# A change to a kernel

A Trainium2 kernel in raw Bass. Each change is traced through the code before it is run; then its result is given, and at the end why.

## The kernel

This version passes the check below. Parts that the changes do not touch are left out, as marked.

~~~python
from contextlib import ExitStack
import numpy as np
import concourse.bass as bass
import concourse.mybir as mybir
from concourse.alu_op_type import AluOpType as ALU
F32, F32R, BF16 = mybir.dt.float32, mybir.dt.float32r, mybir.dt.bfloat16
I32, U32 = mybir.dt.int32, mybir.dt.uint32
ACT = mybir.ActivationFunctionType
AX = mybir.AxisListType.X
P = 128
B, S, D, H = 8, 256, 128, 16
QT = S // P
T = B * S
TT = T // P
# ... lines 15 to 17 left out
G = H // HB
M1 = H // 2
E, TOPK = 8, 2
# ... lines 21 to 24 left out
NA, NB_, NS = 5, 10, 9
ND = NA + NB_
NU = ND + NS
WORDS = 2 + 5
REGION = T + P
ROWS = E * REGION + 2 * P
PAY = D + 1
NOWHERE = 5000
EPS = 1e-5
# ... lines 34 to 40 stand in the diff
LEAD = 6
SC1 = float(DK1) ** -0.5
_c = {}
_n = 0
for _name, _w in (("ident", P), ("cq", 1), ("ck", 1), ("part1", 1), ("part2", 1), ("one8", E),
                  ("choice", E), ("region", E), ("lots", T // P), ("order", NU), ("step", NU), ("wholes", T // (2 * P)), ("dest", TT * TOPK)):
# ... lines 47 to 86 left out
def program(nc, a, out):
    xs = [nc.dram_tensor(f"dispatch{n}", (ROWS, PAY), F32, kind="Internal").ap() for n in range(2)]
    yc = [nc.dram_tensor(f"results{n}", (TOPK * T, D), F32, kind="Internal").ap() for n in range(2)]
    with ExitStack() as ctx:
        def sb(name, shape, dt=F32):
            return ctx.enter_context(nc.sbuf_tensor(name, shape, dt))
        ps = ctx.enter_context(nc.psum_tensor("ps", [P, 8, 512], F32))
        x_sb = sb("x_sb", [P, TT, D])
        cf = sb("cf", [P, CF])
        cbi = sb("cbi", [P, CB // 2], I32)
        cb = cbi[:, :].bitcast(BF16)
        wv0 = sb("wv0", [P, D])
        wr = sb("wr", [P, 2, E])
        wo1 = sb("wo1", [P, M1, D])
        b1t = sb("b1t", [P, E, C0])
# ... lines 102 to 107 stand in the diff
        work = sb("work", [P, 17408])
# ... lines 109 to 115 stand in the diff
        var = sb("var", [P, 2, TT])
        rsq = sb("rsq", [P, 2, TT])
        minus_half = sb("minus_half", [P, TT])
        xn = sb("xn", [P, 2, QT, D])
        wts = sb("wts", [P, 2, TT, TOPK])
        top = sb("top", [P, TT, 8])
        topi = sb("topi", [P, QT, 8], U32)
# ... lines 123 to 138 left out
        skip = sb("skip", [1, 2, E])
        whichp = sb("whichp", [1, 4 * WORDS])
# ... lines 141 to 147 stand in the diff
        att0 = sb("att0", [P, QT, H, DK0])
        chib = sb("chib", [P, 2, S], F32R)
# ... lines 150 to 158 left out
        ident = cst("ident")
# ... lines 160 to 179 left out
        ot0 = work[:, 14848:16896].rearrange("p (r g n) -> p r g n", r=2, g=G)
# ... lines 181 to 188 left out
        xt = sb("xt", [P, 4, 2, PAY])
        ex = sb("ex", [P, 2, 2 * P])
        ht = sb("ht", [P, 2, C0, 2 * P])
        sg = sb("sg", [P, 2, C1, 2 * P])
        ye = sb("ye", [P, 4, 2, D])
# ... lines 194 to 200 stand in the diff
        twice = dict(ctx_hi=B, ctx_split=B, ln_stats0=0, ln_stats1=4 * B, rs_chain0=0, rs_chain1=B, rs_ready0=0, rs_ready1=B, xn_ready=B, xt_psum=B, x_hi=B, x_split=B,
# ... lines 202 to 208 stand in the diff
            twice.update({f"xe_in{k}": 16 * len(range(k, NU, 4)), f"we_in{k}": 16 * len(range(k, NU, 4)), f"es_out{k}": 16 * sum(1 + (u < ND) for u in range(k, NU, 4))})
        s = {n: ctx.enter_context(nc.semaphore(n)) for n in [*once, *twice]}
        def after(l, name, count):
            return s[name], count + l * twice[name]
        block = ctx.enter_context(nc.Block())
        def settle(eng):
            eng.sem_inc(s[{nc.sync: "passed_sp", nc.vector: "passed_ve"}.get(eng, "passed_po")], 1)
        def no(b):
            return 2 * b[0] + b[1]
        def par(b):
            return b[1] % 2
# ... lines 220 to 235 left out
        def pipeline(prologue, body, epilogue):
            prologue()
            for k in range(B):
                body((0, k), k < B - 1, k > 0)
# ... lines 240 to 255 stand in the diff
        def batches(body):
            for k in range(-1, B - 1):
# ... lines 258 to 274 left out
        def _(sp):
# ... lines 276 to 278 left out
            sp.dma_start(ct[:, 0, :], a["ctxT"][:, 0:S]).then_inc(s["ctx_in0"], 16)
            sp.dma_start(cbi[:, :], a["cb"]).then_inc(s["cb_ready"], 16)
            sp.dma_start(wv0[:, :], a["wv0"]).then_inc(s["wv_in"], 16)
            sp.dma_start(ct[:, 1, :], a["ctxT"][:, S:2 * S]).then_inc(s["ctx_in1"], 16)
            sp.dma_start(x_sb[:, 4:TT, :], a["x"][4 * P:T, :].rearrange("(t p) d -> p t d", p=P)).then_inc(s["xb_in"], 16)
            sp.dma_start(wr[:, 0, :], a["wr0"]).then_inc(s["wr_in"], 16)
            sp.dma_start(wr[:, 1, :], a["wr1"]).then_inc(s["wr_in"], 16)
# ... lines 286 to 295 stand in the diff
                if l == 0:
                    sp.wait_ge(s["v_psum"], no(c) - 2)
                    sp.wait_ge(s["ctx_split"], no(c))
                else:
# ... lines 300 to 307 stand in the diff
            def tile(l, t, words):
                k, n = t % 4, lanes(t)
                if t >= 4:
                    sp.wait_ge(*after(l, "e_x", t - 3))
                    sp.wait_ge(*after(l, "e_dst", t - 3))
                row = sp.value_load(tile_row[0:1, l, t:t + 1], min_val=0, max_val=ROWS - 2 * P)
                src = xs[l][bass.ds(row, n * P), :].rearrange("(t p) d -> p t d", p=P)
# ... lines 315 to 320 left out
                src = a["wgu" if l else "w1"][:, bass.ds(expert(words[-1], t) * m, m)]
# ... lines 322 to 335 stand in the diff
                for k in range(2):
                    sp.wait_ge(*after(l, f"sent{k}", 16 * QT * TOPK * B // 2))
                for t in range(NA, NU):
# ... lines 339 to 346 left out
            def all_out(l):
                for k in range(4):
                    sp.wait_ge(*after(l, f"es_out{k}", outs(NU - 4 + k)))
# ... lines 350 to 357 left out
            sp.dma_start(w_dn[:, 0:E * C1 * D], a["wd"]).then_inc(s["wd_in"], 16)
# ... lines 359 to 369 left out
        def _(pe):
# ... lines 371 to 378 left out
            def project0(c, u):
# ... lines 380 to 394 left out
                for gi in range(2):
# ... lines 396 to 399 left out
                    mm = pe.matmul(o, sel[:, g * P:(g + 1) * P], maskb[:, no(c), :], start=False, stop=True)
                mm.then_inc(s["qk_psum"], 1)
            def values0(c, free):
                pe.wait_ge(*free)
                for t in range(QT):
                    o = ps[:, 5, t * P:(t + 1) * P]
                    pe.matmul(o, ct[:, ring(0, c), t * P:(t + 1) * P], wv0[:, :], start=True, stop=False)
                    mm = pe.matmul(o, cstb("ones"), cstb("bv"), start=False, stop=True)
                mm.then_inc(s["v_psum"], 1)
            def scores0(b, r):
# ... lines 410 to 418 left out
                for t in range(QT):
                    if ahead(b, 0):
                        for e in range(2):
                            g, j = divmod(2 * r + e, HB)
                            rows = slice(32 * j, 32 * j + 32)
                            mk = pe.matmul(ps[:, 2 + e, t * S:(t + 1) * S], kb[rows, par(b), g, t * P:(t + 1) * P],
                                           qb[rows, par(b), g, :], start=True, stop=True)
                    if ahead(c, 0):
                        for e in range(2):
                            g, j = divmod((2 * q + e) ^ 2, HB)
                            rows = slice(32 * j, 32 * j + 32)
                            mq = pe.matmul(ps[:, e, t * S:(t + 1) * S], qb[rows, par(c), g, t * P:(t + 1) * P],
                                           kb[rows, par(c), g, :], start=True, stop=True)
# ... lines 432 to 435 left out
            def transpose_max(c, gp):
                pe.wait_ge(s["a_max"], R0 * no(c) + 4 * gp + 4)
# ... lines 438 to 456 stand in the diff
            def untranspose0(b, o0=6):
                pe.wait_ge(*after(0, "pv_evac", 2 * no(b) + 2))
                for t in range(QT):
                    for g in range(G):
                        tr = pe.transpose(ps[:, o0 + t, g * P:(g + 1) * P], ot0[:, par(b), g, t * P:(t + 1) * P], ident)
                tr.then_inc(s["ot_psum"], 1)
            def transpose_t2(l, b, free):
                if free:
# ... lines 465 to 478 stand in the diff
                mm.then_inc(s["lg_psum"], 1)
            def prefix(l, b, free):
                if free:
                    pe.wait_ge(*free)
                pe.wait_ge(*after(l, "hots_done", no(b) + 1))
                if l == 0 and no(b) == 0:
# ... lines 485 to 491 stand in the diff
                mm = pe.matmul(at[:, E:QT * E], ones, hots[:, 0, :], start=False, stop=True, skip_group_check=True)
                if no(b) >= B - 3:
                    o = at[:, QT * E:(QT + 1) * E]
                    pe.matmul(o, ones, seen[:, par(b), :], start=False, stop=False, skip_group_check=True)
                    for t in range(QT):
                        mm = pe.matmul(o, ones, hots[:, t, :], start=False, stop=(t == QT - 1), skip_group_check=True)
                mm.then_inc(s["pfx_psum"], 1)
            pe.wait_ge(s["consts_in"], 16)
            def body0(b):
                c, c2, d, d2 = off(b, 1), off(b, 2), off(b, -1), off(b, -2)
# ... lines 502 to 515 left out
                if here:
                    if behind2:
                        pe.wait_ge(*after(0, "hp_done", no(d2) + 1))
# ... lines 519 to 527 left out
                if has2:
                    if behind:
                        free = (s["o_mul"], no(d) + 1)
                    else:
                        free = (s["qm_ready"], 2 * no(b) + 2) if here else None
# ... lines 533 to 547 left out
            def last0(b):
                d, d2 = off(b, -1), off(b, -2)
# ... lines 550 to 556 left out
                pe.wait_ge(*after(0, "hp_done", no(d2) + 1))
# ... lines 558 to 567 left out
                transpose_t2(0, d, (s["o_mul"], no(d) + 1))
# ... lines 569 to 592 stand in the diff
            chosen = []
            def tile_in(l, t):
                if first_in_word(t):
                    pe.wait_ge(s["table_ready"], tables(l, t))
                    words.append(word_of(pe, l, t))
                chosen.append(expert(words[-1], t))
                pe.wait_ge(*after(l, f"xe_in{t % 4}", 16 * (t // 4 + 1)))
                if t:
                    pe.wait_ge(*after(l, "e_xt", t))
                for k in range(lanes(t)):
                    tr = pe.transpose(ps[:, 0, k * P:(k + 1) * P], xt[:, t % 4, k, 0:D], ident)
                tr.then_inc(s["e_x"], 1)
            def up(l, u, half_, c, bank, c0):
                n, ff = lanes(u) * P, F1 if l else F0
                f = min(P, ff - c * P)
                w = w_up[:, u % 4, half_ * ff + c * P:half_ * ff + c * P + f]
                return pe.matmul(ps[0:f, bank, c0:c0 + n], w, ex[:, u % 2, 0:n], start=True, stop=True)
# ... lines 610 to 622 stand in the diff
                    up(l, u, 0, 1, a0, S)
                    up(l, u, 0, 2, a0 + 1, 0)
                    up(l, u, 1, 2, a0 + 1, S)
                    up(l, u, 1, 0, a0 + 2, 0)
                    mm = up(l, u, 1, 1, a0 + 2, S)
                mm.then_inc(s["e_h"], 1)
            def tile_down(l, u):
                cc, ff = (C1, F1) if l else (C0, F0)
                if u == 0:
                    pe.wait_ge(s["wd_in" if l else "w2_in"], 16)
                pe.wait_ge(*after(l, "e_htev", u + 1))
                if l == 0:
                    pe.wait_ge(*after(l, "e_hta", u + 1))
                if u:
                    pe.wait_ge(*after(l, "e_yev", u))
                e = chosen[NU * l + u]
# ... lines 639 to 649 stand in the diff
                    if t <= NU:
                        tile_up(l, t - 1)
                    if t >= NA + 2:
                        tile_down(l, t - 2)
            words = []
            transpose_x(0, (0, 0), None)
            pe.wait_ge(s["cb_ready"], 16)
            pe.wait_ge(s["wqk_split"], 1)
            pe.wait_ge(s["mask_ready"], 1)
            pe.wait_ge(s["mask_ones"], 1)
            pe.wait_ge(s["bias_ready"], 1)
# ... lines 661 to 667 left out
            def project1(c, u, bank=7):
# ... lines 669 to 673 left out
                for k in range(2):
                    for n, (i, j) in enumerate(((0, 0), (1, 0), (0, 1))):
                        mm = pe.matmul(ps[:, bank, k * S:(k + 1) * S], w1p[:, w, i, (mm_ + k) * P:(mm_ + k + 1) * P],
                                       hl[:, par(c), w, j, :], start=(n == 0), stop=(n == 2))
                mm.then_inc(s["qk_psum"], 1)
            def project1_after(c, u, free, bank=7):
                if free:
                    pe.wait_ge(*free)
                project1(c, u, bank)
            def values1(c, n, free, bank=7):
                t, hf = divmod(n, 2)
                if free:
                    pe.wait_ge(*free)
                for k, (i, j) in enumerate(((0, 0), (1, 0), (0, 1))):
                    mm = pe.matmul(ps[:, bank, :], hl[:, par(c), 1, i, t * P:(t + 1) * P], w1p[:, 2, j, hf * 512:(hf + 1) * 512],
# ... lines 689 to 844 left out
        def _(act):
# ... lines 846 to 848 left out
            def x_high(l, c):
                act.wait_ge(*after(l, "xt_psum", no(c) + 1))
                act.activation(hl[:, par(c), 0, 0, :], m[:, 0:S], ACT.Copy).then_inc(s["x_hi"], 1)
# ... lines 852 to 857 left out
            def values_out0(c):
                act.wait_ge(*after(0, "v_psum", no(c) + 1))
                need(act, *after(0, "pv_psum", 4 * (no(c) - 1)))
                if no(c) == 0:
                    act.wait_ge(s["v0_ready"], 1)
                act.activation(v0[:, par(c), :, :, 0:DK0], ps[:, 5, 0:S].rearrange("p (t h n) -> p t h n", t=QT, h=H),
                               ACT.Copy).then_inc(s["v_evac"], 1)
            def exps0(b, r):
# ... lines 866 to 868 left out
                h = (H * no(b) + 2 * r) % PT
# ... lines 870 to 881 stand in the diff
            act.wait_ge(s["wqk_in"], 16)
            act.activation(wqk[:, :, 0, :], stage[:, 0, :].rearrange("p (w n) -> p w n", w=2), ACT.Copy).then_inc(s["wqk_hi"], 1)
            act.wait_ge(s["mask_in"], 16)
            act.wait_ge(s["mask_clear"], 1)
            act.activation(maskb[0:H, :, :], maskraw, ACT.Copy).then_inc(s["mask_ready"], 1)
# ... lines 887 to 908 left out
            def last0(b):
                d = off(b, -1)
                for r in range(R0):
# ... lines 912 to 916 left out
                    if r == 5:
# ... lines 918 to 934 stand in the diff
            def copy_x(l, t):
                n = lanes(t) * P
                act.wait_ge(*after(l, "e_x", t + 1))
                if t >= 2:
                    act.wait_ge(*after(l, "e_h", t - 1))
                act.activation(ex[:, t % 2, 0:n], ps[:, 0, 0:n], ACT.Copy).then_inc(s["e_xt"], 1)
            def relu(u):
                n = lanes(u) * P
                if first_in_word(u):
                    act.wait_ge(s["table_ready"], tables(0, u))
                    words.append(word_of(act, 0, u))
                chosen.append(expert(words[-1], u))
                act.wait_ge(*after(0, "e_h", u + 1))
# ... lines 948 to 954 stand in the diff
                n, r = lanes(u) * P, u % 2
                act.wait_ge(*after(1, "e_h", u + 1))
                if u >= 2:
                    act.wait_ge(*after(1, "e_htev", u - 1))
# ... lines 959 to 967 left out
            def weights_high(w):
                act.wait_ge(s[f"w1p_in{w % 2}"], 16 * (w // 2 + 1))
                act.activation(w1p[:, w, 0, :], stage[:, w % 2, :], ACT.Copy).then_inc(s["wl_hi"], 1)
# ... lines 971 to 977 left out
            def qk_out(c, u, bank=7):
                act.wait_ge(*after(1, "qk_psum", 8 * no(c) + u + 1))
                dst = (qt1 if u // 4 else kt1)[:, par(c), 2 * (u % 4):2 * (u % 4) + 2, :]
                act.activation(dst, ps[:, bank, :].rearrange("p (k n) -> p k n", k=2), ACT.Copy).then_inc(s["qk_ready"], 1)
            def v_out(c, n, bank=7):
                t, hf = divmod(n, 2)
                act.wait_ge(*after(1, "v_psum", 4 * no(c) + n + 1))
                act.activation(v1[:, par(c), t, hf * 512:(hf + 1) * 512], ps[:, bank, :], ACT.Copy).then_inc(s["v1_evac"], 1)
            def exps1(b, pp, first):
# ... lines 987 to 991 left out
                for e in range(2):
                    bk = ps[:, 2 * (pp % 2) + e, :]
                    for t, cols in ((0, slice(0, P)), (1, slice(P, 3 * P))):
                        ac = act.activation(p1[:, pp % 2, e, cols], bk[:, cols], ACT.Exp, scale=SC1,
# ... lines 996 to 1071 left out
        def _(ve):
# ... lines 1073 to 1104 left out
            def norm_out(l, b):
                if no(b) >= 2:
                    ve.wait_ge(*after(l, f"sent{par(b)}", 16 * QT * TOPK * half(b)))
                normalise(l, b, 1, lambda t: pay[:, par(b), t, 0, 0:D], "pay_ready", after(l, "rs_ready1", no(b) + 1))
            def x_low(l, c):
                ve.wait_ge(*after(l, "x_hi", no(c) + 1))
                ve.tensor_tensor(hl[:, par(c), 0, 1, :], m[:, 0:S], hl[:, par(c), 0, 0, :], ALU.subtract).then_inc(s["x_split"], 1)
            def qk0(c, u):
                w, gp = 1 - u % 2, u // 2
                ve.wait_ge(s["qk_chi"], 4 * no(c) + u + 1)
                dst = (kb if w else qb)[:, par(c), 2 * gp:2 * gp + 2, :].rearrange("p g n -> p (g n)")
                ve.tensor_tensor(dst, ps[:, BANK0[u], :], base0[u % 2], ALU.subtract).then_inc(s["qk_ready"], 1)
# ... lines 1117 to 1129 left out
            def attend0(b, parts=(0, 1, 2)):
# ... lines 1131 to 1136 left out
                if 1 in parts:
                    ve.wait_ge(s["o_rec"], n)
                    ve.tensor_tensor(att0[:, :, :, :], o[:, :, :, 0:DK0], rec0[:, :, :, None].broadcast_to([P, QT, H, DK0]),
# ... lines 1140 to 1144 left out
            def choose(l, b, parts=range(4)):
                n = no(b)
# ... lines 1147 to 1157 stand in the diff
                                     cst("choice")[:, None, :].broadcast_to([P, QT * TOPK, E]),
                                     topi[:, :, 0:TOPK, None].broadcast_to([P, QT, TOPK, E]),
# ... lines 1160 to 1164 left out
            def weight_gap(l):
                ve.wait_ge(*after(l, "top_done", 2 * B))
                ve.tensor_tensor(dlt[:, :], top[:, :, 1], top[:, :, 0], ALU.subtract).then_inc(s["diff_done"], 1)
# ... lines 1168 to 1176 left out
            def place(l, b, parts=(0, 1)):
                n = no(b)
                if 0 in parts:
# ... lines 1180 to 1188 stand in the diff
                    ve.wait_ge(*after(l, "hp_done", n + 1))
# ... lines 1190 to 1196 stand in the diff
                steps[l] += 1
                op.then_inc(s["table"], 1)
                ve.wait_ge(*after(l, "table", steps[l]))
            def wide(ap, n):
                return ap[:, None, :].broadcast_to([1, n, E])
            def pack_words(l, at, w):
# ... lines 1203 to 1209 left out
                ve.tensor_copy(tile_e[:, l, w], packf[:, w]).then_inc(s["table_ready"], 1)
                ve.wait_ge(s["table_ready"], tables(l, at))
            def first_table(l, part):
                n, order = NA, cst("order")[one, 0:NA, None].broadcast_to([1, NA, E])
                if part == 0:
                    step(l, ve.tensor_tensor(wholes[:, :, :], cnt[:, :, None].broadcast_to([1, E, 8]),
                                             cst("wholes")[one, None, :].broadcast_to([1, E, 8]), ALU.is_ge))
                    step(l, ve.tensor_reduce(dbl[:, :], wholes[:, :, :], AX, ALU.add))
                    step(l, ve.tensor_tensor_scan(ends[:, 2, 1:E + 1], cst("one8")[one, :], dbl[:, :], 0.0, ALU.mult, ALU.add))
                    step(l, ve.tensor_scalar(ends[:, 2, 1:E + 1], ends[:, 2, 1:E + 1], float(NA), None, ALU.min))
                    step(l, ve.tensor_tensor(taken[:, 0, 0:E], ends[:, 2, 1:E + 1], ends[:, 2, 0:E], ALU.subtract))
                    step(l, ve.tensor_scalar(skip[:, 0, :], taken[:, 0, 0:E], -2.0 * P, float(REGION), ALU.mult, ALU.add))
                else:
                    step(l, ve.tensor_tensor(past[:, 0:n, :], order, wide(ends[:, 2, 1:E + 1], n), ALU.is_ge))
                    step(l, ve.tensor_tensor(pastn[:, 0:n, :], past[:, 0:n, :], wide(skip[:, 0, :], n), ALU.mult))
                    step(l, ve.tensor_reduce(which[0], past[:, 0:n, :], AX, ALU.add))
                    step(l, ve.tensor_reduce(before[:, 0:n], pastn[:, 0:n, :], AX, ALU.add))
                    step(l, ve.tensor_tensor(tile_row[:, l, 0:n], cst("step")[one, 0:n], before[:, 0:n], ALU.add))
                    pack_words(l, 0, slice(0, 2))
# ... lines 1229 to 1233 left out
                    ve.tensor_reduce(ntl[:, :], lots[:, :, :], AX, ALU.add).then_inc(s["table"], 1)
# ... lines 1235 to 1259 left out
                    ve.tensor_reduce(which[1], past[:, NA:NU, :], AX, ALU.add).then_inc(s["table"], 1)
                    steps[l] += 1
                    step(l, ve.tensor_reduce(before[:, NA:NU], pastn[:, NA:NU, :], AX, ALU.add))
                    ve.tensor_scalar(which[1], which[1], float(E - 1), None, ALU.min).then_inc(s["table"], 1)
# ... lines 1264 to 1281 left out
            def body0(b):
                c, c2, d, d2 = off(b, 1), off(b, 2), off(b, -1), off(b, -2)
# ... lines 1284 to 1311 left out
            def last0(b):
                d, d2 = off(b, -1), off(b, -2)
                row_max(*leader(b, 0))
                choose(0, d2)
# ... lines 1316 to 1348 stand in the diff
            def relu(u):
                n = lanes(u) * P
                if first_in_word(u):
                    words.append(word_of(ve, 0, u))
                chosen.append(expert(words[-1], u))
                ve.wait_ge(*after(0, "e_h", u + 1))
# ... lines 1355 to 1361 stand in the diff
                n, r = lanes(u) * P, u % 2
# ... lines 1363 to 1366 left out
                ve.tensor_tensor(ht[:, r, 0:2, 0:n], sg[:, r, 0:2, 0:n],
                                 ps[:, a0 + 2, :].rearrange("p (c n) -> p c n", c=2)[:, :, 0:n], ALU.mult)
                ve.tensor_tensor(ht[0:F1 - 2 * P, r, 2, 0:n], sg[0:F1 - 2 * P, r, 2, 0:n],
# ... lines 1370 to 1376 stand in the diff
                if l == 0:
                    b2 = b2_bc[:, None, bass.ds(chosen[u] * D, D)].broadcast_to([P, n, D])
                    ve.tensor_tensor(ye[:, u % 4, 0:n, :], y, b2, ALU.add).then_inc(s["e_yev"], 1)
                else:
                    ve.tensor_copy(ye[:, u % 4, 0:n, :], y).then_inc(s["e_yev"], 1)
# ... lines 1382 to 1385 left out
            ve.wait_ge(s["mask_clear"], 1)
            ve.memset(maskb[split3, :, :], 1.0).then_inc(s["mask_ones"], 1)
# ... lines 1388 to 1394 left out
            ve.wait_ge(s["cb_ready"], 16)
# ... lines 1396 to 1542 left out
            for q in range(4):
# ... lines 1544 to 1550 left out
                        ve.wait_ge(s["fin_one"], q + 1)
# ... lines 1552 to 1565 stand in the diff
                po.wait_ge(*after(l, "ctx_hi", no(c) + 1))
                po.tensor_tensor(hl[:, par(c), 1, 1, :], ct[:, ring(l, c), :], hl[:, par(c), 1, 0, :], ALU.subtract).then_inc(s["ctx_split"], 1)
            def inverse_root(l, c, z):
                at = slice(QT * no(c), QT * no(c) + QT)
                v, y, ch = var[:, z, at], rstd[:, z, at], f"rs_chain{z}"
                po.wait_ge(*after(l, f"ln_stats{z}", 4 * no(c) + 4))
                po.tensor_scalar(v, mv[:, z, at, 1], EPS, None, ALU.add).then_inc(s[ch], 1)
                po.wait_ge(*after(l, ch, no(c) + 1))
                po.tensor_tensor(y, v, minus_half[:, 0:QT], ALU.pow).then_inc(s[f"rs_ready{z}"], 1)
            def roots0(k, lo, hi):
                v, y = var[:, 0, lo:hi], rstd[:, 0, lo:hi]
                po.wait_ge(s["ln0_stats"], 2 * hi)
                po.tensor_scalar(v, mv[:, 0, lo:hi, 1], EPS, None, ALU.add).then_inc(s["rs0_var"], 1)
                po.wait_ge(s["rs0_var"], k)
                po.tensor_tensor(y, v, minus_half[:, lo:hi], ALU.pow).then_inc(s["rs0_ready"], 1)
# ... lines 1581 to 1598 left out
            def count_seen(l, b):
                if no(b) == B - 1:
                    return
                po.wait_ge(*after(l, "hots_done", no(b) + 1))
                if no(b):
                    po.wait_ge(*after(l, "pfx_psum", no(b)))
                po.tensor_tensor(seent[:, :], seen[:, par(b), :], hots[:, 0, :], ALU.add).then_inc(s["seen_done"], 1)
                po.wait_ge(*after(l, "seen_done", 2 * no(b) + 1))
                po.tensor_tensor(seen[:, 1 - par(b), :], seent[:, :], hots[:, 1, :], ALU.add).then_inc(s["seen_done"], 1)
            po.wait_ge(s["v0_clear"], 1)
            po.memset(v0[:, :, :, :, DK0], 1.0).then_inc(s["v0_ready"], 1)
# ... lines 1610 to 1612 left out
            po.wait_ge(s["consts_in"], 16)
# ... lines 1614 to 1619 stand in the diff
                    po.tensor_copy(pay[:, par(b), t, :, D].bitcast(U32), dest[:, QT * no(b) + t, :]).then_inc(s["pay_dest"], 1)
                po.tensor_copy(pay[:, par(b), :, 1, 0:D], pay[:, par(b), :, 0, 0:D]).then_inc(s["pay_copy"], 1)
            def send_one(l, b, t, ch):
                if t == 0 and ch == 0:
# ... lines 1624 to 1631 stand in the diff
            def send(l, b):
                for t in range(QT):
                    for ch in range(TOPK):
                        send_one(l, b, t, ch)
# ... lines 1636 to 1639 left out
            def place0(b):
                count_seen(0, b)
                send(0, b)
            def body0(b):
                d, d2, c2, c3 = off(b, -1), off(b, -2), off(b, 2), off(b, 3)
# ... lines 1645 to 1651 left out
                if ahead(b, 3):
                    if no(c3) == 2:
                        roots0(2, 4, TT)
# ... lines 1655 to 1674 stand in the diff
                po.wait_ge(*after(l, f"xe_in{k}", 16 * (t // 4 + 1)))
                if t >= 8:
                    po.wait_ge(*after(l, f"es_out{k}", outs(t - 8)))
                po.tensor_copy(dsti[:, t % 8, 0:n], xt[:, k, 0:n, D].bitcast(U32)).then_inc(s["e_dst"], 1)
            def send_y(l, u):
                k = u % 4
                po.wait_ge(*after(l, "e_dst", u + 1))
                po.wait_ge(*after(l, "e_yev", u + 1))
# ... lines 1683 to 1694 stand in the diff
                if u in (9, 10):
                    context_split(1, (0, u - 9))
            def norm1(b, pp):
# ... lines 1698 to 1700 left out
                po.tensor_tensor(p1[:, r, :, 0:P], p1[:, r, :, 0:P], rc1[:, r, :, 0:1].broadcast_to([P, 2, P]), ALU.mult)
                po.tensor_tensor(p1[:, r, :, P:3 * P], p1[:, r, :, P:3 * P], rc1[:, r, :, 1:2].broadcast_to([P, 2, 2 * P]),
                                 ALU.mult).then_inc(s["s_norm"], 1)
            def body1(b, more, behind):
                d2 = off(b, -2)
# ... lines 1706 to 1722 left out
            inverse_root(1, (0, 1), 0)
# ... lines 1724 to 1730 stand in the diff
            send(1, (0, 6))
# ... lines 1732 to 1734 left out
            for t in range(4):
                slots_of(1, t)
            for u in range(NU):
# ... lines 1738 to 1742 left out
def kernel(**inputs):
# ... lines 1744 to 1749 left out
    for w, n in ((0, "q"), (1, "k")):
        for h in range(H):
            g, j = divmod(h, HB)
            for r in range(3):
                rows = slice(32 * j + DK0 * r, 32 * j + DK0 * (r + 1))
# ... lines 1755 to 1762 left out
    up = np.stack([v["L1_ffn_Wg"], v["L1_ffn_Wu"]], 2)
# ... lines 1764 to 1790 left out
~~~

## The check

Each version is built for the chip and then run in the instruction-level simulator with its race detector on. The run must end, and the outputs must be finite and agree with the reference within bounds. A version can fail by a data race, a semaphore race, a deadlock, NaN or inf, wrong values, a read of memory that it has not written, or a refusal by the build. The simulator fills memory that was never written with NaN and refuses most reads of bytes that still belong to an earlier tile.

## Change 1, to the kernel above

~~~diff
--- before.py
+++ after.py
@@ -34,7 +34,7 @@
 MASKED0 = float(2 ** 30)
 MASKED1 = 1e30
 BANK0 = (5, 4, 4, 5)
-HBANK = ((1, 4), (5, 6))
+HBANK = ((1, 4), (2, 3))
 SC0 = float(DK0) ** -0.5
 PT = 5 * HB
 R0 = H // 2
@@ -102,6 +102,7 @@
         stage = sb("stage", [P, 2, 1024])
         w_up = sb("w_up", [P, 4, 2 * F1])
         w_dn = sb("w_dn", [P, E * C0 * D])
+        blank = w_up[:, :, :].rearrange("p r n -> p (r n)")[:, 0:REGION // P * PAY]
         ra = sb("ra", [P, 3 * 2 * H * DK1], F32R)
         hl = sb("hl", [P, 2, 2, 2, S], F32R)
         ct = sb("ct", [P, 3, S])
@@ -109,7 +110,6 @@
         pay = sb("pay", [P, 2, QT, TOPK, PAY])
         xnt = sb("xnt", [P, S])
         ybuf = sb("ybuf", [P, 2, TOPK, QT, D])
-        blank = sb("blank", [P, PAY])
         bn6 = sb("bn6", [P, TT, 6])
         mv = sb("mv", [P, 2, TT, 2])
         rstd = sb("rstd", [P, 2, TT])
@@ -141,7 +141,6 @@
         which = [whichp[:, 0:NA], whichp[:, 8:8 + NU - NA]]
         packf = sb("packf", [1, WORDS])
         before = sb("before", [1, NU])
-        ends_i = sb("ends_i", [1, 2, E], I32)
         tile_e = sb("tile_e", [1, 2, WORDS], I32)
         tile_row = sb("tile_row", [1, 2, NU], I32)
         rec0 = sb("rec0", [P, QT, H])
@@ -194,7 +193,7 @@
         yfin = work[:, 8192:12288].rearrange("p (c t d) -> p c t d", c=TOPK, t=TT)
         once = """consts_in bias_in xa_in xb_in wv_in wr_in wo_in b1_in b2_in mask_in
             wqk_in wqk_hi wqk_split w2_in wd_in
-            cb_ready mask_clear mask_ones mask_ready half_set v0_clear v0_ready bias_chain bias_ready blank_set blank_ready slots_blank0 slots_blank1
+            cb_ready mask_clear mask_ones mask_ready half_set v0_clear v0_ready bias_chain bias_ready blank_set slots_blank0 slots_blank1
             qk_chi v_evac a_psum a_max mt_psum qm_ready b_psum b_exp ot_psum o_rec o_mul mx_clear seen_set
             s_psum s_max s_nb s_exp s_rec s_norm pt_psum pt_evac v1_evac op_psum wl_hi wl_split fin_in0 fin_in1 fin_in2 fin_in3 fin_one fin_sum out_done
             ctx_in0 ctx_in1 ctx_in2 w1p_in0 w1p_in1 passed_sp passed_ve passed_po ln0_stats rs0_ready ve_chain rs0_var""".split()
@@ -202,7 +201,7 @@
                      qk_psum=4 * B, qk_ready=4 * B, v_psum=B, pv_psum=4 * B, pv_evac=2 * B, x_add=B,
                      pay_ready=B, pay_dest=2 * B, pay_copy=B, t2_psum=B, t2_evac=B, lg_psum=B, top_done=2 * B, idx_done=2 * B,
                      hot_done=B, hots_done=B, seen_done=2 * (B - 1), diff_done=1, exp_done=1, wts_den=1, wts_one=1, wts_done=1, pfx_psum=B,
-                     hp_done=B, slot_ready=B, sent0=256, sent1=256, table=42, table_ready=2, ends_ready=1,
+                     hp_done=B, slot_ready=B, sent0=256, sent1=256, table=42, table_ready=2,
                      e_x=NU, e_xt=NU, e_h=NU, e_hs=0,
                      e_htev=NU, e_hta=NU, e_y=NU, e_yev=NU, e_dst=NU, comb_one=B, comb=B, y_in0=128, y_in1=128)
         for k in range(4):
@@ -240,16 +239,14 @@
             epilogue((0, B - 1))
         def ahead(b, d):
             return not isinstance(b[0], int) or 0 <= no(b) + d < B
-        def lg_at(l, b):
-            if l == 0:
-                return ps[:, 3 if no(b) == B - 1 else 7, 0:QT * E]
-            return ps[:, 2, 3 * P:3 * P + QT * E]
-        def pfx_at(l, b):
-            if l == 0:
-                return ps[:, 3 if no(b) == B - 1 else 7, S:S + (QT + 1) * E]
-            return ps[:, 0, 3 * P:3 * P + (QT + 1) * E]
-        def t2_at(l, b):
-            return ps[:, 2 if l == 0 and no(b) == B - 1 else 7, 0:S]
+        def lg_at(l):
+            return ps[:, 2, 3 * P:3 * P + QT * E] if l else ps[:, 7, 0:QT * E]
+        def pfx_at(l):
+            return ps[:, 0, 3 * P:3 * P + (QT + 1) * E] if l else ps[:, 7, S:S + (QT + 1) * E]
+        def h_banks(u):
+            return HBANK[0] if u < NA else HBANK[u % 2]
+        def y_bank(l, u):
+            return 5 if l == 0 and u < NA else 7
         def need(eng, sem, count):
             if count > 0:
                 eng.wait_ge(sem, count)
@@ -286,10 +283,6 @@
             sp.dma_start(b1t[:, :, :], a["b1t"]).then_inc(s["b1_in"], 16)
             sp.dma_start(b2_bc[:, :], a["b2"].to_broadcast([P, E * D])).then_inc(s["b2_in"], 16)
             sp.dma_start(wo1[:, :, :], a["wo1"]).then_inc(s["wo_in"], 16)
-            sp.wait_ge(s["blank_ready"], 1)
-            for l in range(2):
-                for k in range(2):
-                    sp.dma_start(xs[l][ROWS - (2 - k) * P:ROWS - (1 - k) * P, :], blank[:, :]).then_inc(s[f"slots_blank{l}"], 16)
             sp.dma_start(ct[:, 2, :], a["ctxT"][:, 2 * S:3 * S]).then_inc(s["ctx_in2"], 16)
             sp.dma_start(w_dn[:, :], a["w2"]).then_inc(s["w2_in"], 16)
             def context(l, c):
@@ -300,8 +293,19 @@
                     sp.wait_ge(*after(1, "ctx_split", no(c) - 2))
                 src = a["ctxT"][:, no(c) * S:(no(c) + 1) * S]
                 sp.dma_start(ct[:, ring(l, c), :], src).then_inc(s[f"ctx_in{ring(l, c)}"], 16)
+            def clear(l, lo, hi):
+                for e in range(lo, hi):
+                    n = REGION if e < E else 2 * P
+                    dst = xs[l][e * REGION:e * REGION + n, :].rearrange("(p n) d -> p (n d)", p=P)
+                    sp.dma_start(dst, blank[:, 0:n // P * PAY]).then_inc(s[f"slots_blank{l}"], 16)
+            sp.wait_ge(s["blank_set"], 2)
+            clear(0, 0, 5)
             for k in range(3, B):
                 context(0, (0, k))
+                if k == 3:
+                    clear(0, 5, E + 1)
+                else:
+                    clear(1, 2 * k - 8, 2 * k - 6 + (k == B - 1))
             sp.wait_ge(s["wqk_split"], 1)
             for w in range(2):
                 sp.dma_start(stage[:, w, :], a["w1p"][:, w * 1024:(w + 1) * 1024]).then_inc(s[f"w1p_in{w}"], 16)
@@ -322,14 +326,12 @@
                 sp.dma_start(w_up[:, k, 0:m], src).then_inc(s[f"we_in{k}"], 16)
             def tiles(l):
                 words = []
-                sp.wait_ge(*after(l, "ends_ready", 1))
-                for e in range(E):
-                    row = sp.value_load(ends_i[0:1, l, e:e + 1], min_val=e * REGION, max_val=e * REGION + T - 2 * S)
-                    dst = xs[l][bass.ds(row, 5 * P), :].rearrange("(t p) d -> p t d", p=P)
-                    sp.dma_start(dst, blank[:, None, :].broadcast_to([P, 5, PAY])).then_inc(s[f"slots_blank{l}"], 16)
                 sp.wait_ge(s["table_ready"], tables(l, 0))
                 for k in range(2):
                     sp.wait_ge(*after(l, f"sent{k}", 16 * QT * TOPK * (B - 2) // 2))
+                if l == 0:
+                    for k in range(2):
+                        sp.wait_ge(s[f"slots_blank{k}"], 16 * (E + 1))
                 for t in range(NA):
                     tile(l, t, words)
                 sp.wait_ge(s["table_ready"], tables(l, NA))
@@ -438,19 +440,17 @@
                 for t in range(QT):
                     tr = pe.transpose(m[:, t * P:(t + 1) * P], mx0[:, gp, t, :], ident)
                 tr.then_inc(s["mt_psum"], 1)
-            def out_bank(b, hf):
-                return 6
             def mix0(b, g):
                 pe.wait_ge(s["b_exp"], R0 * no(b) + 2 * (g + 1))
                 if g == 0:
                     pe.wait_ge(s["v_evac"], no(b) + 1)
                     need(pe, s["o_mul"], no(b))
-                if g % 2 == 0 and out_bank(b, g // 2) == 6:
+                if g % 2 == 0:
                     need(pe, *after(0, "pv_evac", 2 * no(b) + g // 2))
                 for t in range(QT):
                     for j in range(HB):
                         h = HB * g + j
-                        mm = pe.matmul(ps[32 * j:32 * j + 32, out_bank(b, g // 2), (g % 2) * S:(g % 2 + 1) * S],
+                        mm = pe.matmul(ps[32 * j:32 * j + 32, 6, (g % 2) * S:(g % 2 + 1) * S],
                                        v0[:, par(b), t, h, :], pt0[:, (H * no(b) + h) % PT, t * S:(t + 1) * S],
                                        start=(t == 0), stop=(t == QT - 1), skip_group_check=True)
                 mm.then_inc(s["pv_psum"], 1)
@@ -465,14 +465,14 @@
                     pe.wait_ge(*free)
                 pe.wait_ge(*after(l, "pay_ready", no(b) + 1))
                 for t in range(QT):
-                    tr = pe.transpose(t2_at(l, b)[:, t * P:(t + 1) * P], pay[:, par(b), t, 0, 0:D], ident)
+                    tr = pe.transpose(m[:, t * P:(t + 1) * P], pay[:, par(b), t, 0, 0:D], ident)
                 tr.then_inc(s["t2_psum"], 1)
             def logits(l, b, free):
                 if free:
                     pe.wait_ge(*free)
                 pe.wait_ge(*after(l, "t2_evac", no(b) + 1))
                 for t in range(QT):
-                    o = lg_at(l, b)[:, t * E:(t + 1) * E]
+                    o = lg_at(l)[:, t * E:(t + 1) * E]
                     mm = pe.matmul(o, xnt[:, t * P:(t + 1) * P], wr[:, l, :], start=True, stop=bool(l), skip_group_check=True)
                     if l == 0:
                         mm = pe.matmul(o, cstb("ones"), cstb("br"), start=False, stop=True, skip_group_check=True)
@@ -485,7 +485,7 @@
                     pe.wait_ge(s["seen_set"], 1)
                 pe.wait_ge(*after(l, "seen_done", 2 * no(b)))
                 tri, ones = cstb("tri"), cstb("ones")
-                at = pfx_at(l, b)
+                at = pfx_at(l)
                 pe.matmul(at[:, 0:QT * E], ones, seen[:, par(b), None, :].broadcast_to([P, QT, E]), start=True, stop=False,
                           skip_group_check=True)
                 pe.matmul(at[:, 0:QT * E], tri, hots[:, :, :], start=False, stop=True, skip_group_check=True)
@@ -569,24 +569,24 @@
                 scores0(b, 7)
                 tile_in(0, 0)
                 logits(0, d, None)
+                tile_up(0, 0)
                 mix0(b, 3)
+                prefix(0, d, after(0, "idx_done", 2 * no(d) + 2))
                 tile_in(0, 1)
-                tile_up(0, 0)
-                prefix(0, d, after(0, "idx_done", 2 * no(d) + 2))
                 untranspose0(b, 2)
+                tile_up(0, 1)
+                tile_down(0, 0)
                 tile_in(0, 2)
-                tile_up(0, 1)
                 pe.wait_ge(*after(0, "hp_done", no(d) + 1))
-                tile_down(0, 0)
                 transpose_t2(0, b, (s["o_mul"], no(b) + 1))
-                tile_in(0, 3)
+                logits(0, b, None)
                 tile_up(0, 2)
-                logits(0, b, None)
                 tile_down(0, 1)
                 prefix(0, b, after(0, "idx_done", 2 * no(b) + 2))
-                tile_in(0, 4)
+                tile_in(0, 3)
                 tile_up(0, 3)
                 tile_down(0, 2)
+                tile_in(0, 4)
                 tile_up(0, 4)
                 tile_down(0, 3)
                 tile_down(0, 4)
@@ -610,13 +610,16 @@
             def tile_up(l, u):
                 pe.wait_ge(*after(l, "e_xt", u + 1))
                 pe.wait_ge(*after(l, f"we_in{u % 4}", 16 * (u // 4 + 1)))
-                if u >= 2:
+                if l == 0:
+                    free = u if u <= NA else u - 1
+                    if free:
+                        pe.wait_ge(*after(l, "e_htev", free))
+                        pe.wait_ge(*after(l, "e_hta", free))
+                elif u >= 2:
                     pe.wait_ge(*after(l, "e_htev", u - 1))
-                    if l == 0:
-                        pe.wait_ge(*after(l, "e_hta", u - 1))
                 if l == 0:
                     for c in range(C0):
-                        mm = up(l, u, 0, c, HBANK[u % 2][c // 2], (c % 2) * S)
+                        mm = up(l, u, 0, c, h_banks(u)[c // 2], (c % 2) * S)
                 else:
                     a0 = 1 + 3 * (u % 2)
                     up(l, u, 0, 0, a0, 0)
@@ -639,11 +642,12 @@
                 for k in range(lanes(u)):
                     for c in range(cc):
                         f = min(P, ff - c * P)
-                        mm = pe.matmul(ps[:, 7, k * P:(k + 1) * P], ht[0:f, u % 2, c, k * P:(k + 1) * P],
+                        mm = pe.matmul(ps[:, y_bank(l, u), k * P:(k + 1) * P], ht[0:f, u % 2, c, k * P:(k + 1) * P],
                                        w_dn[0:f, bass.ds(e * (cc * D) + c * D, D)], start=(c == 0), stop=(c == cc - 1))
                 mm.then_inc(s["e_y"], 1)
             def later_tiles(l):
                 tile_in(l, NA)
+                pe.wait_ge(*after(l, "hp_done", B))
                 for t in range(NA + 1, NU + 2):
                     if t < NU:
                         tile_in(l, t)
@@ -870,12 +874,11 @@
                 act.activation(pt0[:, h:h + 2, :], ps[:, 2:4, :], ACT.Exp, scale=SC0).then_inc(s["b_exp"], 1)
             def take_out0(b, hf):
                 act.wait_ge(*after(0, "pv_psum", 4 * no(b) + 2 * hf + 2))
-                bank = 6
-                act.activation(ot0[:, par(b), 2 * hf:2 * hf + 2, :], ps[:, bank, :].rearrange("p (g n) -> p g n", g=2),
+                act.activation(ot0[:, par(b), 2 * hf:2 * hf + 2, :], ps[:, 6, :].rearrange("p (g n) -> p g n", g=2),
                                ACT.Copy).then_inc(s["pv_evac"], 1)
             def t2_out(l, b):
                 act.wait_ge(*after(l, "t2_psum", no(b) + 1))
-                act.activation(xnt[:, :], t2_at(l, b), ACT.Copy).then_inc(s["t2_evac"], 1)
+                act.activation(xnt[:, :], m[:, 0:S], ACT.Copy).then_inc(s["t2_evac"], 1)
             def weight_exp(l):
                 act.wait_ge(*after(l, "diff_done", 1))
                 act.activation(edl[:, :], dlt[:, :], ACT.Exp).then_inc(s["exp_done"], 1)
@@ -918,17 +921,16 @@
                         take_out0(b, 0)
                     if r == 6:
                         t2_out(0, d)
-                copy_x(0, 0)
+                relu(0)
                 take_out0(b, 1)
                 copy_x(0, 1)
-                relu(0)
+                relu(1)
                 copy_x(0, 2)
-                relu(1)
                 t2_out(0, b)
+                relu(2)
                 copy_x(0, 3)
-                relu(2)
+                relu(3)
                 copy_x(0, 4)
-                relu(3)
                 relu(4)
                 weight_exp(0)
             words, chosen = [], []
@@ -948,7 +950,7 @@
                 if u >= 2:
                     act.wait_ge(*after(0, "e_y", u - 1))
                 for c in range(2):
-                    ac = act.activation(ht[:, u % 2, 2 + c, 0:n], ps[:, HBANK[u % 2][1], c * S:c * S + n], ACT.Relu,
+                    ac = act.activation(ht[:, u % 2, 2 + c, 0:n], ps[:, h_banks(u)[1], c * S:c * S + n], ACT.Relu,
                                         bias=b1t[:, bass.ds(chosen[u], 1), 2 + c])
                 ac.then_inc(s["e_hta"], 1)
             def silu(u):
@@ -1147,11 +1149,11 @@
                 if 0 in parts:
                     ve.wait_ge(*after(l, "lg_psum", n + 1))
                     for t in range(QT):
-                        ve.max(top[:, QT * n + t, :], lg_at(l, b)[:, t * E:(t + 1) * E]).then_inc(s["top_done"], 1)
+                        ve.max(top[:, QT * n + t, :], lg_at(l)[:, t * E:(t + 1) * E]).then_inc(s["top_done"], 1)
                 if 1 in parts:
                     ve.wait_ge(*after(l, "top_done", 2 * n + 2))
                     for t in range(QT):
-                        ve.max_index(topi[:, t, :], top[:, QT * n + t, :], lg_at(l, b)[:, t * E:(t + 1) * E]).then_inc(s["idx_done"], 1)
+                        ve.max_index(topi[:, t, :], top[:, QT * n + t, :], lg_at(l)[:, t * E:(t + 1) * E]).then_inc(s["idx_done"], 1)
                 if 2 in parts:
                     ve.wait_ge(*after(l, "idx_done", 2 * n + 2))
                     ve.tensor_tensor(hot[:, :, :, :].rearrange("p t c e -> p (t c) e"),
@@ -1180,9 +1182,7 @@
                     ve.wait_ge(*after(l, "pfx_psum", n + 1))
                     if n in (B - 3, B - 1):
                         step(l, ve.tensor_tensor(cnt[:, :], totals(l, b), cst("region")[one, :], ALU.subtract))
-                    if n == B - 3:
-                        ve.tensor_copy(ends_i[:, l, :], totals(l, b)).then_inc(s["ends_ready"], 1)
-                    pos = pfx_at(l, b)[:, 0:QT * E].rearrange("p (t e) -> p t e", t=QT)
+                    pos = pfx_at(l)[:, 0:QT * E].rearrange("p (t e) -> p t e", t=QT)
                     ve.tensor_tensor(hp[:, :, :, :], hot[:, :, :, :], pos[:, :, None, :].broadcast_to([P, QT, TOPK, E]),
                                      ALU.mult).then_inc(s["hp_done"], 1)
                 if 1 in parts:
@@ -1190,7 +1190,7 @@
                     with nc.allow_low_precision(reason="slots are whole numbers"):
                         ve.tensor_reduce(sloti[:, par(b), :, :], hp[:, :, :, :], AX, ALU.add).then_inc(s["slot_ready"], 1)
             def totals(l, b):
-                return pfx_at(l, b)[0:1, QT * E:(QT + 1) * E]
+                return pfx_at(l)[0:1, QT * E:(QT + 1) * E]
             one = slice(0, 1)
             steps = [0, 0]
             def step(l, op):
@@ -1316,33 +1316,35 @@
                 row_max(*leader(b, 1))
                 place(0, d2)
                 place_max(b, 1)
+                first_table(0, 0)
+                first_table(0, 1)
                 attend0(d, (0, 1))
                 added0(d)
                 stats(0, d, 1)
                 norm_out(0, d)
-                first_table(0, 0)
-                first_table(0, 1)
+                ve.wait_ge(s["e_x"], 1)
+                ve.tensor_copy(ex[:, 0, :], ps[:, 0, 0:S]).then_inc(s["e_xt"], 1)
                 choose(0, d)
                 relu(0)
                 place(0, d)
                 attend0(b, (0, 1))
                 added0(b)
                 stats(0, b, 1)
+                take_y(0, 0)
+                norm_out(0, b)
                 relu(1)
-                norm_out(0, b)
-                take_y(0, 0)
-                relu(2)
                 choose(0, b)
                 take_y(0, 1)
+                relu(2)
                 place(0, b)
                 weight_gap(0)
                 later_table(0, 0)
+                take_y(0, 2)
                 relu(3)
-                take_y(0, 2)
                 later_table(0, 1)
                 later_table(0, 2)
+                take_y(0, 3)
                 relu(4)
-                take_y(0, 3)
                 weigh(0)
                 take_y(0, 4)
             words, chosen = [], []
@@ -1355,7 +1357,7 @@
                 if u >= 2:
                     ve.wait_ge(*after(0, "e_y", u - 1))
                 for c in range(2):
-                    op = ve.tensor_scalar(ht[:, u % 2, c, 0:n], ps[:, HBANK[u % 2][0], c * S:c * S + n],
+                    op = ve.tensor_scalar(ht[:, u % 2, c, 0:n], ps[:, h_banks(u)[0], c * S:c * S + n],
                                           b1t[:, bass.ds(chosen[u], 1), c], 0.0, ALU.add, ALU.max)
                 op.then_inc(s["e_htev"], 1)
             def gate(u):
@@ -1370,7 +1372,7 @@
                                  ps[0:F1 - 2 * P, a0 + 1, S:S + n], ALU.mult).then_inc(s["e_htev"], 1)
             def take_y(l, u):
                 n = lanes(u)
-                y = ps[:, 7, 0:n * D].rearrange("p (t d) -> p t d", t=n)
+                y = ps[:, y_bank(l, u), 0:n * D].rearrange("p (t d) -> p t d", t=n)
                 ve.wait_ge(*after(l, "e_y", u + 1))
                 if u >= 4:
                     ve.wait_ge(*after(l, f"es_out{u % 4}", outs(u - 4)))
@@ -1552,14 +1554,10 @@
                 op.then_inc(s["fin_sum"], 1)
         @block.gpsimd
         def _(po):
-            po.memset(blank[:, 0:D], 0.0).then_inc(s["blank_set"], 1)
-            po.memset(blank[:, D:PAY].bitcast(I32), NOWHERE).then_inc(s["blank_set"], 1)
             po.memset(minus_half[:, :], -0.5).then_inc(s["half_set"], 1)
-            po.wait_ge(s["blank_set"], 2)
             po.wait_ge(s["half_set"], 1)
             po.memset(v0[:, :, :, :, :].rearrange("p r t h n -> p (r t h n)"), 0.0).then_inc(s["v0_clear"], 1)
             po.memset(work[:, 13312:14336], 0.0).then_inc(s["mask_clear"], 1)
-            po.sem_inc(s["blank_ready"], 1)
             def context_split(l, c):
                 po.wait_ge(s[f"ctx_in{ring(l, c)}"], loads(l, c))
                 po.tensor_copy(hl[:, par(c), 1, 0, :], ct[:, ring(l, c), :]).then_inc(s["ctx_hi"], 1)
@@ -1614,6 +1612,9 @@
             po.tensor_scalar(seen[:, 0, :], cst("region"), 1.0 / P, None, ALU.mult).then_inc(s["seen_set"], 1)
             context_split(0, (0, 1))
             norm_in0((0, 1))
+            rows = blank[:, :].rearrange("p (n d) -> p n d", d=PAY)
+            po.memset(rows[:, :, 0:D], 0.0).then_inc(s["blank_set"], 1)
+            po.memset(rows[:, :, D].bitcast(I32), NOWHERE).then_inc(s["blank_set"], 1)
             def pack(l, b):
                 po.wait_ge(*after(l, "pay_ready", no(b) + 1))
                 for t in range(QT):
@@ -1624,8 +1625,6 @@
                     po.wait_ge(*after(l, "pay_dest", 2 * no(b) + 2))
                     po.wait_ge(*after(l, "pay_copy", no(b) + 1))
                     po.wait_ge(*after(l, "slot_ready", no(b) + 1))
-                    if no(b) == B - 2:
-                        po.wait_ge(s[f"slots_blank{l}"], 16 * (2 + E))
                 po.indirect_dma_start(xs[l], bass.IndirectOffsetOnAxis(ap=sloti[:, par(b), t, ch:ch + 1], axis=0),
                                       pay[:, par(b), t, ch, :], None, bounds_check=ROWS - 1,
                                       oob_is_err=False).then_inc(s[f"sent{par(b)}"], 16)
@@ -1655,20 +1654,22 @@
                     norm_in0(c3)
             def last0(b):
                 d, d2 = off(b, -1), off(b, -2)
-                place0(d2)
+                count_seen(0, d2)
+                send_one(0, d2, 0, 0)
+                send_one(0, d2, 0, 1)
                 inverse_root(0, d, 1)
+                send_one(0, d2, 1, 0)
+                send_one(0, d2, 1, 1)
                 pack(0, d)
                 count_seen(0, d)
+                slots_of(0, 0)
                 send_one(0, d, 0, 0)
                 send_one(0, d, 0, 1)
                 inverse_root(0, b, 1)
                 send_one(0, d, 1, 0)
                 send_one(0, d, 1, 1)
                 pack(0, b)
-                for t in range(4):
-                    slots_of(0, t)
                 send_y(0, 0)
-                send_y(0, 1)
                 send(0, b)
             def slots_of(l, t):
                 k, n = t % 4, lanes(t)
@@ -1683,12 +1684,12 @@
                 for n in range(lanes(u)):
                     po.indirect_dma_start(yc[l], bass.IndirectOffsetOnAxis(ap=dsti[:, u % 8, n:n + 1], axis=0), ye[:, k, n, :],
                                           None, bounds_check=TOPK * T - 1, oob_is_err=False).then_inc(s[f"es_out{k}"], 16)
-            po.wait_ge(s["slots_blank0"], 32)
+            po.wait_ge(s["slots_blank0"], 16 * (E + 1))
             batches(body0)
             last0((0, B - 1))
-            slots_of(0, 4)
-            slots_of(0, 5)
-            for u in range(2, NU):
+            for t in range(1, NA):
+                slots_of(0, t)
+            for u in range(1, NU):
                 send_y(0, u)
                 if u + 4 < NU:
                     slots_of(0, u + 4)
@@ -1724,7 +1725,7 @@
             po.wait_ge(s["wl_split"], 3)
             po.tensor_scalar(seen[:, 0, :], cst("region"), 1.0 / P, None, ALU.mult).then_inc(s["seen_set"], 1)
             po.wait_ge(s["seen_set"], 2)
-            po.wait_ge(s["slots_blank1"], 32)
+            po.wait_ge(s["slots_blank1"], 16 * (E + 1))
             for k in range(B):
                 body1((0, k), k < B - 2, k > 0)
             count_seen(1, (0, 6))
~~~

### Trace

1. The diff in order.
- `HBANK` second pair goes from (5, 6) to (2, 3).
- `blank` becomes a view of `w_up`, `REGION // P * PAY` words wide. The old `blank`, `ends_i`, and semaphores `blank_ready` and `ends_ready` go.
- `lg_at`, `pfx_at` and t2 use fixed banks 7, or 2 and 0 for l=1. `h_banks` and `y_bank` are new.
- SP drops the two small blank stores and gains `clear(l, lo, hi)`, a wait `blank_set` >= 2, `clear(0, 0, 5)`, then clears between the `context` calls.
- `tiles(l)` drops the per-expert blanking and gains waits of 16 * (E + 1) on both `slots_blank`.
- PE: bank 6 is fixed in `mix0`, `last0` is reordered, `tile_up` waits change, `later_tiles` waits `hp_done`.
- ACT and VE: `last0` is reordered, and VE takes over the copy of tile 0 into `ex`.
- Pool: the blank memsets move after `norm_in0((0, 1))`. `send_one` loses its blank wait, `last0` is reordered, and the waits before `batches(body0)` and `body1` rise from 32 to 16 * (E + 1).

2. Size of the view. REGION = 2048 + 128 = 2176, so 17 rows per partition, times PAY 129 = 2193 words. `w_up` has 4 * 2 * F1 words. F1 is not printed, but `ht` rows `0:F1 - 2 * P` put it above 256. It fits from F1 = 275 on; the value is left out.

3. Coverage of `clear`. For e < 8, rows e*2176 to (e+1)*2176; for e = 8, rows 17408 to 17664 = ROWS. The destination is 128 x 2193 words, or 128 x 258 for the last. The source has the same shape. Values are 128 zeros and NOWHERE per row from the two Pool memsets. Every row is covered.

4. Do the counts add up? Layer 0: 5 + 4 = 9 DMAs, 144. Layer 1: k=4 gives 0..1, k=5 gives 2..3, k=6 gives 4..5, k=7 gives 6..8, in all 9, 144. The waits ask 16 * 9 = 144. They ask for the full total, so the partial counts of DMAs in flight, which the Trainium skill's DMA page warns of, do no harm.

5. Can expert weights overwrite `blank` while a clear still reads it? `tile` writes `w_up` only after `tiles(0)` has waited 144 on both semaphores. Those waits precede tile 0, which closes the question.

6. Tile 0 and `e_xt`. VE waits `e_x` >= 1 and copies bank 0 into `ex[:, 0, :]`; PE waits `e_xt` >= 1 before transposing tile 1, and ACT's copy of tile 1 waits `e_x` >= 2. VE's increment therefore precedes ACT's. `tile_up(0, 0)` waits the same count, so the mixed increments are ordered.

7. Hidden banks. For u = 0..4 of layer 0 the pair is (1, 4). `tile_up` now waits `e_htev` and `e_hta` >= u, so tile u-1 has been evacuated before the pair is rewritten. For u = 5 the pair is (2, 3) with free = 5; for u = 6 it is (1, 4) with free = 5, so tile 4 has left (1, 4). At u = 7 free = 6 covers tile 5 in (2, 3). The result bank is 5 for u < 5 and 7 afterwards; `later_tiles` waits `hp_done` >= B before it goes on, so the last prefix in bank 7 has been read by `place`. Consistent.

8. Start-up order, SP against Pool. SP, after `b2`, `wo1`, context 2 and `w2`, waits `blank_set` >= 2. Pool reaches the memsets after `context_split(0, (0, 1))` and `norm_in0((0, 1))`. Their context input was issued by SP before the wait, so this first pair of waits does not lock.

9. SP next issues five clears (80 on `slots_blank0`), then `context(0, (0, 3))`. For l = 0 that call starts with `sp.wait_ge(s["v_psum"], no(c) - 2)`, i.e. 1, and `sp.wait_ge(s["ctx_split"], no(c))`, i.e. 3. Only after it comes `clear(0, 5, E + 1)`, which would bring the count from 80 to 144.

10. Who brings `ctx_split` to 3? Its increment stands in Pool's `context_split`, one per batch. The printed prologue call is for batch 1; batch 0's call would lie in the left-out lines before it. That makes 2. Batch 2 must be split before SP moves.

11. Where is batch 2 split? After the prologue Pool defines its helpers and then runs `po.wait_ge(s["slots_blank0"], 16 * (E + 1))`, then `batches(body0)`. `body0` names `c2 = off(b, 2)`, and its printed tail uses only `c3`, for `norm_in0`. The split of batch 2 also overwrites `hl[:, 0, 1]`, which batch 0's projections read, and `context_split` itself has no wait for that. It therefore fits inside `body0` at b = 0, not in the prologue. The call is in left-out lines (1645 to 1651 most likely), and lines 1636 to 1639 are left out too, so this placement is inferred.

12. Values under that placement. Pool waits `slots_blank0` >= 144 at 80. SP waits `ctx_split` >= 3 at 2. SP's next clears stand behind its wait on one instruction stream, and Pool's next split behind its own. No other printed engine increments either semaphore. Before the change Pool waited for 32, supplied by the two stores that SP issued before any `context` wait, so the removed block carried the release.

13. Could another order release it? Context 2's data is loaded before the wait, and ACT can only raise `ctx_hi` after Pool's copy into `hl`. Neither helps. A batch 2 split in the prologue would be the only escape, and the prologue's printed order of batches 0 and 1, with a two-slot `hl`, speaks against it.

14. Layer 1's wait of 144 on `slots_blank1` depends on contexts 4 to 7 of layer 0, all passed before layer 1. No cycle there.

15. Weighing. The bank changes, tile 0 copy and `w_up` alias hold on the printed lines. The circular wait of steps 9 to 12 comes at the start, on every schedule, before any of the reordered tail runs. The forecast is a hang, with doubt left only by the unseen place of the batch 2 split.

Verdict before the run: it deadlocks (chance of passing: 22 in 100).

### Result

The version deadlocked.

~~~text
DeadlockException: Deadlock detected!
simulate(): machine quiescent with 16 timeline(s) still parked — deadlock:
  Core 0: SP waits for PL, PL waits for SP.
  Core 0: SP is stuck at I-75 (DMACopy, kernel.py:295): ctx_split (Sem172) is 2 and must be >= 3. PL I-12529 (TensorTensor, kernel.py:1565) would add 1, but comes 8 instructions after I-12517, where PL is stuck; 13 more instructions would add 
~~~

## Trying a fix

Steps 9 to 12 found it. SP is stuck with `ctx_split` at 2 of 3, and Pool, whose I-12529 would add 1, stands at I-12517, likely the wait on `slots_blank0`. The message is cut. All nine layer 0 clears must precede the `context` waits.

~~~diff
--- before.py
+++ after.py
@@ -300,10 +300,8 @@
                     sp.dma_start(dst, blank[:, 0:n // P * PAY]).then_inc(s[f"slots_blank{l}"], 16)
             sp.wait_ge(s["blank_set"], 2)
-            clear(0, 0, 5)
+            clear(0, 0, E + 1)
             for k in range(3, B):
                 context(0, (0, k))
-                if k == 3:
-                    clear(0, 5, E + 1)
-                else:
+                if k > 3:
                     clear(1, 2 * k - 8, 2 * k - 6 + (k == B - 1))
             sp.wait_ge(s["wqk_split"], 1)
~~~

SP now issues nine clears, 144 on `slots_blank0`, before it waits for `ctx_split`, so Pool's wait is met without SP passing `context(0, (0, 3))`. Layer 1 keeps its nine clears and its 144. The patch adds no storage and no new wait. The remaining risk is a second fault in the reordered `last0` tail or in left-out lines, which the hang kept from running; the printed waits there look consistent. Chance of passing: 77 in 100.

The patched version passed the check.

The run confirms that issuing all nine layer 0 clears first ends the hang, and that the tail in `last0` passes; the patched version was not run on a chip. The cut message does not name the semaphore on which Pool stood; the patch moves only increments of `slots_blank0` ahead of SP's wait, so its pass shows that it was that one. It cures the fault and gives up only the placing of four clears behind context 3's load. "must precede" is too strong: Pool's wait could instead stand later, after its third split and before the first scatter (the lines where both would stand in `body0` are left out).

## Why change 1 failed

The deciding rule, from the code, is that a wait must not stand before work that its own producer awaits before it supplies the counts asked for. In the patched version Pool's wait still stands before the third split, but SP awaits that split only after it has issued all nine clears. Before the change Pool asked for 32, met by two stores that SP issued before any `context` wait. The Trainium skill's page on debugging hangs lists unsatisfiable semaphore waits as a usual cause of hangs, so a chip would hang too (not run).

The trace in hindsight. The forecast was right. Steps 9, 10 and 12 decided it, and their counts hold.

Step 13 is false in "the prologue's printed order of batches 0 and 1": only `context_split(0, (0, 1))` is printed, and batch 0's call is left out, as step 10 itself says. It is also false in naming ACT as what raises `ctx_hi`: the increment is attached to Pool's own `tensor_copy` in `context_split`, which leaves the conclusion unchanged.

Step 1 miscounts in "the two small blank stores": the removed loop issued four, two for each layer.

Step 11 rested on left-out lines. Its "at b = 0" stays unproven, since `batches` runs `range(-1, B - 1)` and the trip could be an earlier one. The message settles what matters: the third split comes after Pool's stuck instruction. Step 10's count of two, partly inferred, is confirmed.

Step 2's size depended on the unprinted F1; the version did build, and the patched version passed. That pass also agrees with step 15's reading of the bank changes, the tile 0 copy and the `w_up` alias.

To carry over. When the increments that a consumer's wait counts are spread between the producer's own waits, list every wait the producer must pass before the last of them, and check that none needs, directly or through another engine, work that the consumer does only after its own wait.
